# Finer-grained degree and scale-row preparation in the setup stage, and a re-timed split of the normalised features across the scalar, pool and load queues

A Trainium2 kernel in raw Bass, reviewed for correctness before it was run.

## The reference

~~~python
import numpy as np
import jax
import jax.numpy as jnp
def _softmax(x, axis=-1):
    return jax.nn.softmax(x, axis=axis)
def _gelu(x):
    return jax.nn.gelu(x, approximate=True)
def _silu(x):
    return jax.nn.silu(x)
def _sigmoid(x):
    return jax.nn.sigmoid(x)
def _layernorm(x, axis=-1, eps=1e-05):
    m = jnp.mean(x, axis=axis, keepdims=True)
    v = jnp.var(x, axis=axis, keepdims=True)
    return (x - m) / jnp.sqrt(v + eps)
def _scatter_add(tgt, idx, src, axis=0):
    return tgt.at[idx].add(src)
def _segment_sum(src, seg, n):
    return jax.ops.segment_sum(src, seg, n)
kernel_name = 'mk_adj_ffn_d1_adj_r2_8a59fe'
def setup_inputs(seed: int=0):
    np.random.seed(seed)
    _w = jnp.asarray
    def _rec_inputs():
        import jax
        import jax.numpy as jnp
        _gk = jax.random.key(seed)
        x = 7.22e-05 + 1 * jax.random.normal(jax.random.fold_in(_gk, 1), (8, 2048, 128), jnp.float32)
        _w = (1.0 + jnp.arange(2048, dtype=jnp.float32)) ** (-0.5)
        _w = _w / _w.mean()
        _pij = jnp.clip(0.00390625 * _w[:, None] * _w[None, :], 0.0, 1.0)
        _a = jax.random.uniform(jax.random.fold_in(_gk, 2), (2048, 2048)) < _pij
        _a = jnp.logical_or(_a, jnp.swapaxes(_a, -1, -2))
        _a = jnp.logical_or(_a, jnp.eye(2048, dtype=bool))
        _af = _a.astype(jnp.float32)
        _af = _af * jax.random.uniform(jax.random.fold_in(_gk, 3), (2048, 2048), jnp.float32, 0.05, 0.119748)
        adj = _af
        return (x, adj)
    x, adj = _rec_inputs()
    def _L0_gnn_setup():
        import jax, jax.numpy as jnp
        import numpy as np
        B, N, F_IN, F_OUT = (8, 2048, 128, 128)
        key = jax.random.key(seed)
        k1, k2, k3 = jax.random.split(key, 3)
        H = jax.random.normal(k1, (B, N, F_IN), dtype=jnp.float32)
        W = jax.random.normal(k2, (F_IN, F_OUT), dtype=jnp.float32) * (1.0 / np.sqrt(F_IN))
        A = jax.random.normal(k3, (N, N), dtype=jnp.float32) * (1.414 * np.sqrt(2.0 / (N + N)))
        return {'H': H, 'W': W, 'A': A}
    _L0_gnn_all = _L0_gnn_setup()
    _L0_gnn_in = {k: v for k, v in _L0_gnn_all.items() if k in ('W',)}
    del _L0_gnn_all
    def _L0_ffn_setup():
        import jax, jax.numpy as jnp
        import numpy as np
        NUM_EXPERTS = 8
        TOP_K = 2
        B, S, D = (8, 4096, 128)
        def _moe(tokens, router_w, w1, b1, w2, b2):
            N = tokens.shape[0]
            E = router_w.shape[0]
            logits = tokens.astype(jnp.float32) @ router_w.astype(jnp.float32).T
            probs = jax.nn.softmax(logits, axis=-1)
            rw, re = jax.lax.top_k(probs, TOP_K)
            if TOP_K > 1:
                rw = rw / jnp.maximum(rw.sum(-1, keepdims=True), 1e-12)
            rw = rw.astype(tokens.dtype)
            combine = jnp.zeros((N, E), tokens.dtype).at[jnp.arange(N)[:, None], re].set(rw)
            out = tokens
            for e in range(E):
                h = jax.nn.gelu(tokens @ w1[e] + b1[e], approximate=False)
                y = h @ w2[e] + b2[e]
                out = out + combine[:, e:e + 1] * y
            return out
        key = jax.random.key(seed)
        ks = jax.random.split(key, 4)
        scale = 1.0 / np.sqrt(D).astype(np.float32)
        return {'input_embeddings': jax.random.normal(ks[0], (B, S, D), jnp.float32), 'router_w': jax.random.normal(ks[1], (NUM_EXPERTS, D), jnp.float32) * scale, 'w1': jax.random.normal(ks[2], (NUM_EXPERTS, D, D), jnp.float32) * scale, 'b1': jnp.zeros((NUM_EXPERTS, D), jnp.float32), 'w2': jax.random.normal(ks[3], (NUM_EXPERTS, D, D), jnp.float32) * scale, 'b2': jnp.zeros((NUM_EXPERTS, D), jnp.float32)}
    _L0_ffn_all = _L0_ffn_setup()
    _L0_ffn_in = {k: v for k, v in _L0_ffn_all.items() if k in ('router_w', 'w1', 'b1', 'w2', 'b2')}
    del _L0_ffn_all
    return {'x': x, 'adj': adj, 'L0_gnn_W': _L0_gnn_in['W'], 'L0_ffn_router_w': _L0_ffn_in['router_w'], 'L0_ffn_w1': _L0_ffn_in['w1'], 'L0_ffn_b1': _L0_ffn_in['b1'], 'L0_ffn_w2': _L0_ffn_in['w2'], 'L0_ffn_b2': _L0_ffn_in['b2']}
def reference(x, adj, L0_gnn_W, L0_ffn_router_w, L0_ffn_w1, L0_ffn_b1, L0_ffn_w2, L0_ffn_b2):
    import jax
    import jax.numpy as jnp
    def _L0_gnn_ref(H, W, A):
        import jax, jax.numpy as jnp
        import numpy as np
        B, N, F_IN, F_OUT = (8, 2048, 128, 128)
        HW = jnp.einsum('bnf,fo->bno', H, W)
        A_norm = jax.nn.relu((A + A.T) * 0.5)
        D = jnp.sum(A_norm, axis=1)
        D_safe = jnp.where(D > 0, D, 1.0)
        d_inv_sqrt = jnp.where(D > 0, D_safe ** (-0.5), 0.0)
        DAD = d_inv_sqrt[:, None] * A_norm * d_inv_sqrt[None, :]
        L_norm = jnp.eye(N, dtype=H.dtype) - DAD
        out = jnp.einsum('nm,bmo->bno', L_norm, HW)
        return jax.nn.relu(out)
    def _L0_ffn_ref(input_embeddings, router_w, w1, b1, w2, b2):
        import jax, jax.numpy as jnp
        import numpy as np
        NUM_EXPERTS = 8
        TOP_K = 2
        B, S, D = (8, 4096, 128)
        def _moe(tokens, router_w, w1, b1, w2, b2):
            N = tokens.shape[0]
            E = router_w.shape[0]
            logits = tokens.astype(jnp.float32) @ router_w.astype(jnp.float32).T
            probs = jax.nn.softmax(logits, axis=-1)
            rw, re = jax.lax.top_k(probs, TOP_K)
            if TOP_K > 1:
                rw = rw / jnp.maximum(rw.sum(-1, keepdims=True), 1e-12)
            rw = rw.astype(tokens.dtype)
            combine = jnp.zeros((N, E), tokens.dtype).at[jnp.arange(N)[:, None], re].set(rw)
            out = tokens
            for e in range(E):
                h = jax.nn.gelu(tokens @ w1[e] + b1[e], approximate=False)
                y = h @ w2[e] + b2[e]
                out = out + combine[:, e:e + 1] * y
            return out
        b, s, d = input_embeddings.shape
        tokens = input_embeddings.reshape(b * s, d)
        return _moe(tokens, router_w, w1, b1, w2, b2).reshape(b, s, d)
    x = x + _L0_gnn_ref(_layernorm(x, axis=-1), L0_gnn_W, adj)
    x = x + _L0_ffn_ref(_layernorm(x, axis=-1), L0_ffn_router_w, L0_ffn_w1, L0_ffn_b1, L0_ffn_w2, L0_ffn_b2)
    return x
_drawn_inputs = setup_inputs
def setup_inputs(seed=0):
    import zlib
    import numpy as np
    out = dict(_drawn_inputs(seed))
    spreads = {'L0_ffn_b1': (0.0, 0.354), 'L0_ffn_b2': (0.0, 0.1)}
    factors = {}
    for name, (base, spread) in spreads.items():
        noise = np.random.default_rng([zlib.crc32(name.encode()), seed]).standard_normal(out[name].shape)
        drawn = base * np.exp(spread * noise) if base else spread * noise
        out[name] = jnp.asarray(drawn.astype(out[name].dtype))
    for name, factor in factors.items():
        out[name] = (out[name] * factor).astype(out[name].dtype)
    return out
~~~

## The kernel before

This version passed the check below.

Parts that the change does not touch are left out, as marked.

~~~python
import concourse.bass as bass
from concourse import mybir
from contextlib import ExitStack
FP32 = mybir.dt.float32
FP32R = mybir.dt.float32r
U32 = mybir.dt.uint32
ALU = mybir.AluOpType
ACT = mybir.ActivationFunctionType
AX = mybir.AxisListType
P = 128
class Plan:
    pass
def gnn_moe_kernel(nc, x, adj, gnn_w, router_w, w1, b1, w2, b2, out):
    B, N, D = x.shape
    E = router_w.shape[0]
    MB = N // P
    CW = 512
    NC = N // CW
    Q = CW // P
    U = NC * B
    PAIRS = B // 2
    v = Plan()
# ... lines 23 to 26 left out
    v.s_dram = nc.dram_tensor("s_scratch", (NC, P, MB, CW), FP32, kind="Internal").ap()
    v.xn_dram = nc.dram_tensor("xn_scratch", (B, P, MB, D), FP32, kind="Internal").ap()
    v.z_dram = nc.dram_tensor("z_scratch", (U, P, 2, CW), FP32, kind="Internal").ap()
    v.c_dram = nc.dram_tensor("c_scratch", (U, 3 * E, CW), FP32, kind="Internal").ap()
    v.res_dram = nc.dram_tensor("res_scratch", (U, P, CW), FP32, kind="Internal").ap()
    ctx = ExitStack()
    with ctx:
        limit = nc.sbuf_usable_end
        cursor = [nc.sbuf_base]
        def sb(name, shape, dt, at=None):
            c = cursor if at is None else at
            size = 4
# ... lines 39 to 44 left out
        def sem(name):
            return ctx.enter_context(nc.semaphore(name))
        v.banks = [ctx.enter_context(nc.psum_tensor(f"bank{i}", [P, 512], FP32)) for i in range(8)]
# ... lines 48 to 116 left out
        at = [region[4]]
        v.deg_low = sb("deg_low", [P, MB, NC], FP32, at)
        v.deg_up = sb("deg_up", [P, MB, MB], FP32, at)
        v.deg_parts = sb("deg_parts", [P, 2, MB], FP32, at)
        v.deg = sb("deg", [P, MB], FP32, at)
        v.deg_pos = sb("deg_pos", [P, MB], FP32, at)
        v.deg_safe = sb("deg_safe", [P, MB], FP32, at)
        v.deg_root = sb("deg_root", [P, MB], FP32, at)
        v.d_inv = sb("d_inv", [P, MB], FP32, at)
        v.diag_d = sb("diag_d", [P, Q, P], FP32, at)
        assert at[0] <= region[4] + Q * CW * 4, at
        v.w_raw = sb("w_raw", [P, 2, E, P], FP32, [region[4]])
        at = [region[0]]
        v.w1_hi = sb("w1_hi", [P, E, P], FP32R, at)
        v.w1_lo = sb("w1_lo", [P, E, P], FP32R, at)
        v.w2_hi = sb("w2_hi", [P, E, P], FP32R, at)
        v.w2_lo = sb("w2_lo", [P, E, P], FP32R, at)
        v.b2_raw = sb("b2_raw", [2 * E, P], FP32, at)
        v.b2_lo = sb("b2_lo", [E, P], FP32R, at)
# ... lines 136 to 142 left out
        R = v.R = 4
# ... lines 144 to 178 left out
def ln_program(nc, sem, v):
    B, MB, EPS = v.B, v.MB, v.EPS
    HB = MB // 2
# ... lines 182 to 195 left out
    def statistics(dve, b, half, s):
# ... lines 197 to 203 left out
        for m in ms:
            last = dve.bn_aggr(out=v.x_mv[:, m, :], in_=v.x_stats[:, m, :])
        last.then_inc(ln.mv_done, 1)
        dve.wait_ge(ln.mv_done, n + 1)
        dve.tensor_scalar(v.x_var[:, ms[0]:ms[-1] + 1], v.x_mv[:, ms[0]:ms[-1] + 1, 1], EPS, None,
                          ALU.add).then_inc(ln.var_done, 1)
    def root(pool, b, half):
        part = slice(half * HB, (half + 1) * HB)
        wait(pool, ln.done, 2 * b + half - 1)
        pool.wait_ge(ln.var_done, 2 * b + half + 1)
        pool.tensor_tensor(out=v.x_rstd[:, part], in0=v.x_var[:, part], in1=v.neg_half[:, part],
                           op=ALU.pow).then_inc(ln.rstd_done, 1)
    def shift(dve, b, half):
        part = slice(half * HB, (half + 1) * HB)
        dve.wait_ge(ln.rstd_done, 2 * b + half + 1)
        wait(dve, ln.done, 2 * b + half - 1)
        dve.scalar_tensor_tensor(out=v.x_shift[:, part], in0=v.x_mv[:, part, 0], scalar=-1.0, in1=v.x_rstd[:, part],
                                 op0=ALU.mult, op1=ALU.mult).then_inc(ln.shift_done, 1)
    def apply(act, b, half, s):
        raw = 0 if isinstance(b, int) and b < 2 else s
# ... lines 224 to 227 left out
        for i in range(HB):
            m = half * HB + i
            last = act.activation(v.xn_in[half][:, i, :], v.x_raw[raw][:, m, :], ACT.Identity,
                                  bias=v.x_shift[:, m:m + 1], scale=v.x_rstd[:, m:m + 1])
        last.then_inc(ln.done, 1)
    def load(sp, b, half):
        raw = 0 if b < 2 else b % 2
# ... lines 235 to 243 left out
    def high(act, u, half, s):
        act.activation(v.x_hi[2 * s + half][:, :, :], v.xn_in[half][:, :, :], ACT.Copy).then_inc(ln.x_hi_done, 1)
    def low(pool, u, half, s):
        pool.wait_ge(ln.x_hi_done, 2 * u + half + 1)
        pool.tensor_tensor(out=v.x_lo[2 * s + half][:, :, :], in0=v.xn_in[half][:, :, :],
# ... lines 249 to 252 left out
def setup_stage(nc, sem, v):
    B, N, D, E, MB, CW, NC, Q = v.B, v.N, v.D, v.E, v.MB, v.CW, v.NC, v.Q
# ... lines 255 to 271 left out
    d_row_ready = v.d_row_ready = sem("d_row_ready")
    small_in = v.small_in = sem("small_in")
    v.small_loads = 3
    def groups(k):
        out = [("low", k, g, Q * g, min(Q, k + 1 - Q * g)) for g in range(k // Q + 1)]
        out += [("up", k, g, Q * g, min(Q, k - Q * g)) for g in range((k + Q - 1) // Q)]
        return out
    every = [g for k in range(MB) for g in groups(k)]
    last_of_step = [sum(len(groups(kk)) for kk in range(k + 1)) for k in range(MB)]
    LNB = 4
    STATS_AFTER, APPLY_AFTER = (5, 9), (7, 11)
    def low_stores(k):
        whole = (k + 1) // Q
        return [(c0, c1) for c0, c1 in ((1, whole), (whole, whole + 1)) if c1 > c0 >= 1 and c0 * Q <= k]
    def stores_before(k, up_to=None):
        same = [kk for kk in range(k % 2, k, 2)]
        return 16 * sum(len(low_stores(kk)) for kk in same), 16 * sum(kk >= Q for kk in same)
    v.s_stores = [(low_out[i], stores_before(MB + i)[0]) for i in range(2)]
    v.s_stores += [(up_out[i], stores_before(MB + i)[1]) for i in range(2)]
    def sync(sp):
        for k in range(MB):
            s = k % 3
            if k >= 3:
                sp.wait_ge(summed, last_of_step[k - 3])
            sp.dma_start(low[s][:, 0:(k + 1) * P], v.adj[k * P:(k + 1) * P, 0:(k + 1) * P]).then_inc(low_in[s], 16)
            if k:
                sp.dma_start(up[s][:, 0:k, :],
# ... lines 299 to 309 left out
    def gpsimd(pool):
        pool.memset(ident[:, :], 0.0).then_inc(consts_made, 1)
        pool.memset(ones[:, :], 1.0).then_inc(consts_made, 1)
        pool.memset(v.neg_half[:, :], -0.5).then_inc(consts_made, 1)
        for e in range(E):
            pool.memset(v.iota_e[:, :, e:e + 1], float(e)).then_inc(consts_made, 1)
        pool.wait_ge(consts_made, 3 + E)
        pool.affine_select(out=ident[:, :], in_=ident[:, :], compare_op=ALU.not_equal, fill=1.0,
                           base=0, pattern=[[-1, P]], channel_multiplier=1).then_inc(consts_made, 1)
        for b in range(2):
            for half in range(2):
                ln.root(pool, b, half)
            if b == 0:
                for half in range(2):
                    ln.low(pool, 0, half, 0)
        pool.wait_ge(deg_ready, 6)
        pool.tensor_tensor(out=v.deg_root[:, :], in0=v.deg_safe[:, :], in1=v.neg_half[:, :],
                           op=ALU.pow).then_inc(root_ready, 1)
    def scalar(act):
        act.dma_start(v.gnn_w_sb[:, :], v.gnn_w).then_inc(small_in, 16)
        with nc.allow_non_contiguous_dma(reason="small transposed constants"):
            act.dma_start(v.rwt_sb[:, :], v.router_w.rearrange("e d -> d e")).then_inc(small_in, 16)
            act.dma_start(v.b1_sb[:, :], v.b1.rearrange("e h -> h e")).then_inc(small_in, 16)
        for n, (kind, k, g, j0, nj) in enumerate(every):
            act.wait_ge(summed, n + 1)
            owed_low, owed_up = stores_before(k)
            if kind == "low" and g == 1:
                wait(act, low_out[k % 2], owed_low)
            if kind == "up" and g == 0 and k >= Q:
                wait(act, up_out[k % 2], owed_up)
                act.wait_ge(deg_added, k - 2)
            src = v.total[n % 4][:, 0:nj * P]
            if kind == "low":
                dst = s0[:, k, 0:nj * P] if g == 0 else s_low[k % 2][:, j0 * P - CW:(j0 + nj) * P - CW]
                act.activation(dst, src, ACT.Relu, accum_out=v.deg_low[:, k, g:g + 1]).then_inc(relued, 1)
            else:
                dst = s0[:, j0:j0 + nj, k * P:(k + 1) * P] if k < Q else s_up[k % 2][:, j0:j0 + nj, :]
                act.activation(dst, src.rearrange("p (a f) -> p a f", f=P), ACT.Relu).then_inc(relued, 1)
            if n + 1 == last_of_step[k] and k >= Q:
                act.wait_ge(relued, n + 1)
                for c0, c1 in low_stores(k):
                    end = min((k + 1) * P, c1 * CW)
# ... lines 352 to 358 left out
                act.dma_start(v.s_dram[k // Q, :, 0:k, (k % Q) * P:(k % Q + 1) * P],
                              s_up[k % 2][:, 0:k, :]).then_inc(up_out[k % 2], 16)
            if k in APPLY_AFTER and n + 1 == last_of_step[k]:
                b = APPLY_AFTER.index(k)
                for half in range(2):
                    ln.apply(act, b, half, b)
                if b == 0:
                    act.wait_ge(ln.done, 2)
                    for half in range(2):
                        ln.high(act, 0, half, 0)
        for c in range(NC):
            act.wait_ge(d_spread, c + 1)
            act.activation(v.d_row[:, c * CW:(c + 1) * CW], v.banks[4 + c % 2][:, :], ACT.Copy).then_inc(d_row_ready, 1)
    def tensor(pe):
        pe.wait_ge(consts_made, 4 + E)
        for n, (kind, k, g, j0, nj) in enumerate(every):
            s = k % 3
            if (kind, g) == ("low", 0):
                pe.wait_ge(low_in[s], 16 * (k // 3 + 1))
                if k:
                    pe.wait_ge(up_in[s], 16 * len([kk for kk in range(1, k + 1) if kk % 3 == s]))
            if n >= LNB:
                pe.wait_ge(summed, n - LNB + 1)
            bank = v.banks[n % LNB]
            for i in range(nj):
                j = j0 + i
                src = up[s][:, j, :] if kind == "low" and j < k else low[s][:, j * P:(j + 1) * P]
                last = pe.transpose(bank[:, i * P:(i + 1) * P], src, ident[:, :])
            last.then_inc(turned, 1)
        for c in range(NC):
            pe.wait_ge(diag_ready, c + 1)
            if c >= 2:
                pe.wait_ge(d_row_ready, c - 1)
            pe.matmul(v.banks[4 + c % 2][:, :], ones[:, :],
                      v.diag_d[:, :, :].rearrange("p a f -> p (a f)"), start=True, stop=True).then_inc(d_spread, 1)
    def vector(dve):
        dve.memset(v.deg_low[:, :, :], 0.0).then_inc(deg_ready, 1)
        dve.memset(v.deg_up[:, :, :], 0.0).then_inc(deg_ready, 1)
        dve.wait_ge(deg_ready, 2)
        for n, (kind, k, g, j0, nj) in enumerate(every):
            s = k % 3
            dve.wait_ge(turned, n + 1)
            if n >= 4:
                dve.wait_ge(relued, n - 3)
            src = (low[s][:, j0 * P:(j0 + nj) * P] if kind == "low"
                   else up[s][:, j0:j0 + nj, :].rearrange("p a f -> p (a f)"))
            dve.tensor_tensor(out=v.total[n % 4][:, 0:nj * P], in0=v.banks[n % LNB][:, 0:nj * P], in1=src,
                              op=ALU.add).then_inc(summed, 1)
            if kind == "up" and j0 + nj == k:
                dve.wait_ge(relued, n + 1)
                part = s0[:, 0:k, k * P:(k + 1) * P] if k < Q else s_up[k % 2][:, 0:k, :]
                dve.tensor_reduce(out=v.deg_up[:, k, 0:k], in_=part, axis=AX.X, op=ALU.add).then_inc(deg_added, 1)
            if k in STATS_AFTER and n + 1 == last_of_step[k]:
                b = STATS_AFTER.index(k)
                for half in range(2):
                    ln.statistics(dve, b, half, b)
                for half in range(2):
                    ln.shift(dve, b, half)
        dve.wait_ge(relued, len(every))
        dve.wait_ge(deg_added, MB - 1)
        dve.tensor_reduce(out=v.deg_parts[:, 0, :], in_=v.deg_low[:, :, :], axis=AX.X, op=ALU.add)
        dve.tensor_reduce(out=v.deg_parts[:, 1, :], in_=v.deg_up[:, :, :].rearrange("p k j -> p j k"),
                          axis=AX.X, op=ALU.add).then_inc(deg_ready, 1)
        dve.wait_ge(deg_ready, 3)
        dve.tensor_tensor(out=v.deg[:, :], in0=v.deg_parts[:, 0, :], in1=v.deg_parts[:, 1, :], op=ALU.add).then_inc(deg_ready, 1)
        dve.wait_ge(deg_ready, 4)
        dve.tensor_scalar(v.deg_pos[:, :], v.deg[:, :], 0.0, None, ALU.is_gt).then_inc(deg_ready, 1)
        dve.wait_ge(deg_ready, 5)
        dve.tensor_scalar(v.deg_parts[:, 0, :], v.deg_pos[:, :], -1.0, 1.0, ALU.mult, ALU.add).then_inc(safe_step, 1)
        dve.wait_ge(safe_step, 1)
        dve.scalar_tensor_tensor(out=v.deg_safe[:, :], in0=v.deg[:, :], scalar=0.5, in1=v.deg_parts[:, 0, :],
                                 op0=ALU.mult, op1=ALU.add).then_inc(deg_ready, 1)
        dve.wait_ge(root_ready, 1)
        dve.tensor_tensor(out=v.d_inv[:, :], in0=v.deg_root[:, :], in1=v.deg_pos[:, :], op=ALU.mult).then_inc(deg_ready, 1)
        dve.wait_ge(deg_ready, 7)
        for half in range(2):
            dve.tensor_scalar(v.d_col[:, half * MB:(half + 1) * MB], v.d_inv[:, :], -0.5, None, ALU.mult).then_inc(deg_ready, 1)
        for c in range(NC):
            if c:
                dve.wait_ge(d_spread, c)
            dve.tensor_tensor(out=v.diag_d[:, :, :], in0=ident[:, None, :].to_broadcast([P, Q, P]),
                              in1=v.d_inv[:, c * Q:(c + 1) * Q][:, :, None].to_broadcast([P, Q, P]),
                              op=ALU.mult).then_inc(diag_ready, 1)
    stage = Plan()
    stage.sync, stage.gpsimd, stage.tensor, stage.scalar, stage.vector = sync, gpsimd, tensor, scalar, vector
    return stage
def wait(eng, semaphore, n):
    if not isinstance(n, int) or n > 0:
        eng.wait_ge(semaphore, n)
def graph_stage(nc, sem, v):
    B, E, MB, CW, NC, Q, U, PAIRS = v.B, v.E, v.MB, v.CW, v.NC, v.Q, v.U, v.PAIRS
    ident = v.ident
    HB = MB // 2
# ... lines 452 to 488 left out
    v.half_used = half_used
    ROUTE_STEPS = 8
    ln = v.ln
    x_hi_done, x_lo_done = ln.x_hi_done, ln.x_lo_done
    def lows_before(c, r):
        return NC * c + r - 2
    def over_units(eng, body):
        for c in range(NC):
            for s in range(2):
                body(c, 0, s, B * c + s)
            end = PAIRS - (c in (0, NC - 1))
            with eng.Fori(1, end) as p:
                for s in range(2):
                    body(c, p, s, 2 * p + (B * c + s))
            if end < PAIRS:
                for s in range(2):
                    body(c, PAIRS - 1, s, B * (c + 1) - 2 + s)
    def ln_parts(c, u):
        known = isinstance(u, int)
        return c == 0 and not (known and u + 2 >= B), c == 0 and not (known and (u == 0 or u + 1 >= B))
    def sync(sp):
        def load_s(c, r):
            first = (r + c) % NC * Q
            sp.wait_ge(l_lo_done, lows_before(c, r))
            sp.dma_start(v.s_st[:, :, :], v.s_dram[c][:, first:first + Q, :]).then_inc(s_loaded, 16)
        def load_x(c, b, u, half):
            wait(sp, x_lo_done, 2 * u + half - 1)
            for i in range(2):
# ... lines 517 to 519 left out
                             ).then_inc(xn_loaded[half], 16)
        for c, b in ((c, b) for c in range(NC) for b in range(B)):
            u = B * c + b
            if u + 3 < B:
                if u == 0:
                    sp.wait_ge(l_lo_done, 2)
                    sp.wait_ge(l_lo_early, 2)
                for half in range(2):
                    ln.load(sp, u + 3, half)
            for ahead, half in ((1, 1), (2, 0)):
                if B <= u + ahead < U:
                    if u + ahead == B:
                        sp.wait_ge(ln.stored[half], 16 * B)
                    load_x((u + ahead) // B, (u + ahead) % B, u + ahead, half)
            wait(sp, x1_done, u)
            sp.dma_start(v.x_res[:, :, :],
                         v.x[b, c * CW:(c + 1) * CW, :].rearrange("(q p) f -> p q f", p=P)
                         ).then_inc(x_res_in, 16)
            if b % 2 == 0 and c + 1 < NC:
                if u == 0:
                    sp.wait_ge(l_lo_early, 2)
                    for stored, count in v.s_stores:
                        sp.wait_ge(stored, count)
# ... lines 543 to 547 left out
            if u == v.weights_unit - 1:
                sp.wait_ge(half_used, 2 * u)
                sp.wait_ge(l_lo_done, lows_before(NC, 0))
                v.load_weights(sp)
            if u == v.weights_unit + 2:
                v.place_b2_low(sp)
    def tensor(pe):
        def propagate(c, s, u, half, blocks):
# ... lines 556 to 562 left out
            if blocks[-1] == HB - 1:
                last.then_inc(half_used, 1)
        def project(u):
            pe.wait_ge(acc_copied, u + 1)
            wait(pe, x1_done, u)
            for q in range(Q):
                last = pe.matmul(ps_w[:, q * P:(q + 1) * P], v.y_t[:, q * P:(q + 1) * P], v.gnn_w_sb[:, :],
                                 start=True, stop=True)
            last.then_inc(w_done, 1)
        def turn_z(u):
            pe.wait_ge(z_done, u + 1)
            for q in range(Q):
                last = pe.transpose(ps_z[:, q * P:(q + 1) * P], v.z[:, q, :], ident[:, :])
            last.then_inc(zt_done, 1)
        def route(u):
            pe.wait_ge(z_t_done, u + 1)
            wait(pe, logits_copied, u)
            for q in range(Q):
                last = pe.matmul(ps_r[:, q * E:(q + 1) * E], v.z_t[:, q * P:(q + 1) * P], v.rwt_sb[:, :],
                                 start=True, stop=True)
            last.then_inc(logits_done, 1)
        def turn_gate(u):
            pe.wait_ge(gate_done, u + 1)
            wait(pe, gate_copied, u)
            for q in range(Q):
                last = pe.transpose(ps_c[0:3 * E, q * P:(q + 1) * P], v.gate_parts[:, q, :], ident[:, :])
            last.then_inc(gate_turned, 1)
        def body(c, p, s, u):
            known = isinstance(u, int)
            if known and u == 0:
                pe.wait_ge(l_lo_early, 1)
                pe.wait_ge(v.small_in, 16 * v.small_loads)
            elif known and s == 0 and p == 0:
                pe.wait_ge(l_lo_done, lows_before(c + 1, 0))
            pe.wait_ge(x_lo_done, 2 * u + 1)
            wait(pe, acc_copied, u - 1)
            propagate(c, s, u, 0, range(0, Q))
# ... lines 600 to 623 left out
    def scalar(act):
        def l_high(c, r):
            act.wait_ge(l_made, NC * c + r + 1)
            if c >= 2:
                act.wait_ge(half_used, 2 * B * (c - 1))
            src = v.s_st[:, :, :] if c else v.s0[:, r * Q:(r + 1) * Q, :]
            act.activation(v.l_hi[c % 2][:, bass.ds(r * Q, Q), :], src, ACT.Copy).then_inc(l_hi_done, 1)
        def x_high(u, half, s, chunk):
            if chunk:
                act.wait_ge(xn_loaded[half], 32 * u + (32 - 32 * B))
# ... lines 634 to 637 left out
        def copy_acc(u, s):
            act.wait_ge(half_used, 2 * u + 2)
            wait(act, w_done, u)
            act.activation(v.y_t[:, :], acc[s][:, :], ACT.Copy).then_inc(acc_copied, 1)
        def copy_z(u):
            act.wait_ge(zt_done, u + 1)
            wait(act, logits_done, u)
            wait(act, z_lo_done, u)
            act.activation(v.z_t[:, :], ps_z[:, :], ACT.Copy).then_inc(z_t_done, 1)
            wait(act, z_stored, 16 * u)
            act.wait_ge(z_t_done, u + 1)
            act.activation(v.z_hl[:, 0, :], v.z_t[:, :], ACT.Copy).then_inc(z_hi_done, 1)
        def copy_gate(u):
            act.wait_ge(gate_turned, u + 1)
            wait(act, gate_stored, 16 * u)
            act.activation(v.gate_t[:, :], ps_c[0:3 * E, :], ACT.Copy).then_inc(gate_copied, 1)
            act.wait_ge(gate_copied, u + 1)
            act.dma_start(v.c_dram[bass.ds(u, 1)].rearrange("a e n -> (a e) n"), v.gate_t[:, :]).then_inc(gate_stored, 16)
        def store_z(u):
            act.wait_ge(res_done, u + 1)
            act.dma_start(v.res_dram[bass.ds(u, 1)].rearrange("a p n -> (a p) n"),
                          v.res[:, :, :].rearrange("p q f -> p (q f)")).then_inc(res_stored, 16)
            act.wait_ge(z_hi_done, u + 1)
            act.wait_ge(z_lo_done, u + 1)
            act.dma_start(v.z_dram[bass.ds(u, 1)].rearrange("a p h n -> (a p) h n"),
                          v.z_hl[:, :, :].bitcast(FP32)).then_inc(z_stored, 16)
        def exps(u):
            act.wait_ge(shift_done, u + 1)
            act.activation(v.expo[:, :, :], v.shifted[:, :, :], ACT.Exp).then_inc(exp_done, 1)
        for r in range(NC):
            l_high(0, r)
        x_high(1, 0, 1, False)
        def body(c, p, s, u):
            known = isinstance(u, int)
            ln_ahead, ln_late = ln_parts(c, u)
            if not (known and u < 2):
                exps(u - 2)
            if ln_late:
                ln.apply(act, u + 1, 1, 1 - s)
            if not (known and u + 1 >= U):
                x_high(u + 1, 1, 1 - s, c > 0 or (known and u + 1 >= B))
            if ln_ahead:
                ln.apply(act, u + 2, 0, s)
            if not (known and u < 2):
                copy_gate(u - 2)
            if s == 1 and c + 1 < NC:
                l_high(c + 1, p)
            if not (known and u + 2 >= U):
                x_high(u + 2, 0, s, c > 0 or (known and u + 2 >= B))
            if known and u == v.weights_unit:
                v.weights_high(act)
            if not (known and u < 1):
                copy_z(u - 1)
                store_z(u - 1)
            copy_acc(u, s)
        over_units(act, body)
        exps(U - 2)
        copy_gate(U - 2)
# ... lines 696 to 699 left out
    def gpsimd(pool):
        def l_low(c, r):
            pool.wait_ge(l_hi_done, NC * c + r + 1)
            src = v.s_st[:, :, :] if c else v.s0[:, r * Q:(r + 1) * Q, :]
            pool.tensor_tensor(out=v.l_lo[c % 2][:, bass.ds(r * Q, Q), :], in0=src,
                               in1=v.l_hi[c % 2][:, bass.ds(r * Q, Q), :].bitcast(FP32),
                               op=ALU.subtract).then_inc(l_lo_done, 1)
        def rstds(u):
            pool.wait_ge(var_done, u + 1)
            pool.tensor_tensor(out=v.rstd[:, :], in0=v.var_eps[:, :], in1=v.neg_half[:, 0:Q],
                               op=ALU.pow).then_inc(rstd_done, 1)
        l_low(0, 1)
        for stored, count in v.s_stores:
            pool.wait_ge(stored, count)
        l_low(0, 3)
        ln.low(pool, 1, 0, 1)
        def body(c, p, s, u):
            known = isinstance(u, int)
            ln_ahead, ln_late = ln_parts(c, u)
            if ln_ahead:
                ln.root(pool, u + 2, 0)
            if not (known and u + 1 >= U):
                ln.low(pool, u + 1, 1, 1 - s)
            if not (known and u < 1):
                rstds(u - 1)
            if not (known and u + 2 >= U):
                ln.low(pool, u + 2, 0, s)
            if ln_ahead:
                ln.root(pool, u + 2, 1)
            if s == 1 and c + 1 < NC:
                l_low(c + 1, p)
            if known and u == v.weights_unit:
                v.weights_low(pool)
        over_units(pool, body)
        rstds(U - 1)
    def vector(dve):
        def make_l(c, r):
            if c:
                dve.wait_ge(s_loaded, 16 * (NC * (c - 1) + r + 1))
            group = v.s_st if c else v.s0[:, r * Q:(r + 1) * Q, :]
            for j in range(Q):
# ... lines 741 to 743 left out
            if isinstance(r, int) and r == 0:
                last.then_inc(l_scaled, 1)
                dve.wait_ge(l_scaled, c + 1)
                for j in range(Q):
                    part = group[:, j, j * P:(j + 1) * P]
                    last = dve.tensor_tensor(out=part, in0=part, in1=ident[:, :], op=ALU.add)
            last.then_inc(l_made, 1)
        def l_low_early(r):
            dve.wait_ge(l_hi_done, r + 1)
            dve.tensor_tensor(out=v.l_lo[0][:, r * Q:(r + 1) * Q, :], in0=v.s0[:, r * Q:(r + 1) * Q, :],
                              in1=v.l_hi[0][:, r * Q:(r + 1) * Q, :].bitcast(FP32), op=ALU.subtract).then_inc(l_lo_early, 1)
        def mid(u):
# ... lines 756 to 758 left out
            dve.scalar_tensor_tensor(out=v.x1[:, :, :].rearrange("p q f -> p (q f)"), in0=ps_w[:, :], scalar=0.0,
                                     in1=v.x_res[:, :, :].rearrange("p q f -> p (q f)"),
                                     op0=ALU.max, op1=ALU.add).then_inc(x1_done, 1)
            dve.wait_ge(x1_done, u + 1)
            for q in range(Q):
                last = dve.bn_stats(out=v.stats[:, q, :], in_=v.x1[:, q, :])
            dve.drain()
            for q in range(Q):
                last = dve.bn_aggr(out=v.mv[:, q, :], in_=v.stats[:, q, :])
            last.then_inc(mv_done, 1)
            dve.wait_ge(mv_done, u + 1)
            dve.tensor_scalar(v.var_eps[:, :], v.mv[:, :, 1], v.EPS, None, ALU.add).then_inc(var_done, 1)
            dve.wait_ge(rstd_done, u + 1)
            wait(dve, zt_done, u)
            for q in range(Q):
                last = dve.tensor_scalar(v.z[:, q, :], v.x1[:, q, :], v.mv[:, q, 0:1], v.rstd[:, q:q + 1],
                                         ALU.subtract, ALU.mult)
            last.then_inc(z_done, 1)
            dve.wait_ge(z_done, u + 1)
            wait(dve, res_stored, 16 * u)
            dve.tensor_tensor(out=v.res[:, :, :], in0=v.x1[:, :, :], in1=v.z[:, :, :], op=ALU.add).then_inc(res_done, 1)
        def z_low(u):
            dve.wait_ge(z_hi_done, u + 1)
            dve.tensor_tensor(out=v.z_hl[:, 1, :], in0=v.z_t[:, :], in1=v.z_hl[:, 0, :].bitcast(FP32),
                              op=ALU.subtract).then_inc(z_lo_done, 1)
        def gates_first(u):
# ... lines 785 to 791 left out
            for q in range(Q):
                last = dve.max_index(out=v.top_idx[:, q, :], in_max=v.top_val[:, q, :], in_values=logits[:, q, :])
            last.then_inc(idx_done, 1)
            wait(dve, exp_done, u)
            dve.tensor_tensor(out=v.shifted[:, :, :], in0=logits[:, :, :], in1=v.top_val[:, :, 0:1].to_broadcast([P, Q, E]),
                              op=ALU.subtract).then_inc(shift_done, 1)
        def gates_second(u):
# ... lines 799 to 807 left out
            dve.tensor_tensor(out=v.is_top[:, :, :], in0=v.is_1st[:, :, :], in1=v.is_2nd[:, :, :],
                              op=ALU.add).then_inc(route_step, 1)
            dve.wait_ge(exp_done, u + 1)
            dve.tensor_reduce(out=v.sum_all[:, :], in_=v.expo[:, :, :], axis=AX.X, op=ALU.add)
            dve.wait_ge(route_step, first + 4)
            dve.tensor_tensor(out=v.picked[:, :, :], in0=v.expo[:, :, :], in1=v.is_top[:, :, :],
                              op=ALU.mult).then_inc(route_step, 1)
            dve.wait_ge(route_step, first + 5)
            dve.tensor_reduce(out=v.sum_top[:, :], in_=v.picked[:, :, :], axis=AX.X, op=ALU.add).then_inc(route_step, 1)
            dve.wait_ge(route_step, first + 6)
            dve.scalar_tensor_tensor(out=v.guarded[:, :], in0=v.sum_all[:, :], scalar=1e-12, in1=v.sum_top[:, :],
                                     op0=ALU.mult, op1=ALU.max).then_inc(route_step, 1)
            dve.wait_ge(route_step, first + 7)
            dve.reciprocal(v.inv_top[:, :], v.guarded[:, :]).then_inc(route_step, 1)
            dve.wait_ge(route_step, first + 8)
            gate, high, low = (v.gate_parts[:, :, i * E:(i + 1) * E] for i in range(3))
            wait(dve, gate_turned, u)
            dve.tensor_tensor(out=gate, in0=v.picked[:, :, :],
                              in1=v.inv_top[:, :, None].to_broadcast([P, Q, E]), op=ALU.mult).then_inc(gate_step, 1)
            dve.wait_ge(gate_step, 2 * u + 1)
            dve.tensor_copy(high.bitcast(FP32R), gate).then_inc(gate_step, 1)
            dve.wait_ge(gate_step, 2 * u + 2)
            dve.tensor_tensor(out=low.bitcast(FP32R), in0=gate, in1=high, op=ALU.subtract).then_inc(gate_done, 1)
        dve.wait_ge(v.deg_ready, 9)
        dve.wait_ge(v.d_row_ready, 1)
        make_l(0, 0)
        make_l(0, 1)
        l_low_early(0)
        make_l(0, 2)
        make_l(0, 3)
        l_low_early(2)
        dve.wait_ge(v.d_row_ready, NC)
        def body(c, p, s, u):
            known = isinstance(u, int)
            ln_ahead, ln_late = ln_parts(c, u)
            if ln_late:
                ln.shift(dve, u + 1, 1)
            if ln_ahead:
                ln.statistics(dve, u + 2, 0, s)
            if not (known and u < 2):
                gates_second(u - 2)
            if ln_ahead:
# ... lines 850 to 868 left out
def expert_stage(nc, sem, v):
    B, E, CW, NC, Q, U, PAIRS, R = v.B, v.E, v.CW, v.NC, v.Q, v.U, v.PAIRS, v.R
# ... lines 871 to 873 left out
    LAG = 3
# ... lines 875 to 899 left out
    def weights_high(act):
        for i, high in enumerate((v.w1_hi, v.w2_hi)):
            act.wait_ge(weights_in[i], 16)
            act.activation(high[:, :, :], v.w_raw[:, i, :, :], ACT.Copy).then_inc(w_hi_made, 1)
        act.wait_ge(b2_in, 32)
        act.activation(v.b2_parts[0:2 * E, :], v.b2_raw[:, :], ACT.Copy).then_inc(w_hi_made, 1)
    def weights_low(pool):
        for i, (high, low) in enumerate(((v.w1_hi, v.w1_lo), (v.w2_hi, v.w2_lo))):
# ... lines 908 to 916 left out
    v.load_weights, v.weights_high, v.weights_low, v.place_b2_low = load_weights, weights_high, weights_low, place_b2_low
    def over_units(eng, body):
        for s in range(2):
            body(0, s, s)
# ... lines 921 to 923 left out
    def sync(sp):
        def body(h, s, u):
            if not isinstance(u, int):
                u = sp.snap(u)
# ... lines 928 to 933 left out
            for half in range(2):
                first = half * E // 2
                wait(sp, gated_done, E * u - 2 * E + first + E // 2 if not isinstance(u, int) or u >= 2 else 0)
                sp.dma_start(v.c_all[s][:, first:first + E // 2, :],
                             unit_gates[:, first:first + E // 2, :].rearrange(
# ... lines 939 to 944 left out
            for rows, part in (((0, 2 * E), (E, 3 * E)), ((2 * E, 3 * E), (E, 2 * E))):
                sp.dma_start(v.c_parts[s][rows[0]:rows[1], :].bitcast(FP32),
                             unit_gates[:, part[0]:part[1], :].rearrange("a e n -> (a e) n")).then_inc(c_in[s], 16)
            wait(sp, fin_done, u - 1)
            sp.dma_start(v.r_e[s][:, :],
# ... lines 950 to 967 left out
    def tensor(pe):
        def up_product(s, u, e):
# ... lines 970 to 975 left out
            pe.matmul(ps_h[k][:, :], v.w1_hi[:, e, :], v.z_e[s][:, 1, :], start=False, stop=False)
            pe.matmul(ps_h[k][:, :], v.w1_lo[:, e, :], v.z_e[s][:, 0, :], start=False, stop=True).then_inc(h_done, 1)
        def down_product(s, u, e):
            t = E * u + e
# ... lines 980 to 986 left out
            pe.matmul(ps_o[s][:, :], v.w2_hi[:, e, :], lo[:, :], start=False, stop=False)
            pe.matmul(ps_o[s][:, :], v.w2_lo[:, e, :], hi[:, :], start=False, stop=(e == E - 1)).then_inc(o_done, 1)
        def turn_out(u):
            pe.wait_ge(ot_copied, u + 1)
            wait(pe, fin_done, u)
            for q in range(Q):
                last = pe.transpose(ps_t[:, q * P:(q + 1) * P], v.o_t[:, q * P:(q + 1) * P], v.ident[:, :])
            last.then_inc(o_turned, 1)
        pe.wait_ge(w_hi_made, 3)
        pe.wait_ge(w_lo_made, 3)
        pe.wait_ge(b2_placed, 16)
        def body(h, s, u):
            known = isinstance(u, int)
            for e in range(E):
# ... lines 1001 to 1011 left out
    def scalar(act):
# ... lines 1013 to 1018 left out
        def high(u, e):
            t = E * u + e
            act.wait_ge(gated_done, t + 1)
            wait(act, o_done, t - R + 1)
            act.activation(v.g_hi[e % R][:, :], v.gated[e % R][:, :], ACT.Copy).then_inc(hi_done, 1)
        def copy_out(u, s):
            act.wait_ge(o_done, E * u + E)
# ... lines 1026 to 1074 left out
_INS = ["x", "adj", "L0_gnn_W", "L0_ffn_router_w", "L0_ffn_w1", "L0_ffn_b1", "L0_ffn_w2", "L0_ffn_b2"]
def kernel(**inputs):
# ... lines 1077 to 1081 left out
    for name in _INS:
        a = np.ascontiguousarray(inputs[name])
        arrays[f"in_{name}"] = a
        args.append(nc.dram_tensor(f"in_{name}", a.shape, mybir.dt.from_np(a.dtype), kind="ExternalInput").ap())
    args.append(nc.dram_tensor("out", inputs["x"].shape, FP32, kind="ExternalOutput").ap())
# ... lines 1087 to 1090 left out
~~~

## The change

The change shortens the path from the adjacency pass to the first graph product. Row sums are taken per group as groups arrive. The inverse root of the degrees is split so that the first chunk's scale row is spread early. Three `diag_d` buffers and four PSUM banks let the remaining rows follow behind the first Laplacian block. In the unit loop, both halves of unit u+1's high and low parts are now made in body u, with the chunk loads moved to match and an explicit `last` flag replacing the bound tests.

~~~diff
--- before.py
+++ after.py
@@ -122,9 +122,9 @@
         v.deg_pos = sb("deg_pos", [P, MB], FP32, at)
         v.deg_safe = sb("deg_safe", [P, MB], FP32, at)
         v.deg_root = sb("deg_root", [P, MB], FP32, at)
         v.d_inv = sb("d_inv", [P, MB], FP32, at)
-        v.diag_d = sb("diag_d", [P, Q, P], FP32, at)
+        v.diag_d = [sb(f"diag_d{i}", [P, Q, P], FP32, at) for i in range(3)]
         assert at[0] <= region[4] + Q * CW * 4, at
         v.w_raw = sb("w_raw", [P, 2, E, P], FP32, [region[4]])
         at = [region[0]]
         v.w1_hi = sb("w1_hi", [P, E, P], FP32R, at)
@@ -277,8 +277,10 @@
         out += [("up", k, g, Q * g, min(Q, k - Q * g)) for g in range((k + Q - 1) // Q)]
         return out
     every = [g for k in range(MB) for g in groups(k)]
     last_of_step = [sum(len(groups(kk)) for kk in range(k + 1)) for k in range(MB)]
+    def ups_until(k):
+        return sum(kind == "up" and kk <= k for kind, kk, _, _, _ in every)
     LNB = 4
     STATS_AFTER, APPLY_AFTER = (5, 9), (7, 11)
     def low_stores(k):
         whole = (k + 1) // Q
@@ -322,10 +324,11 @@
             if b == 0:
                 for half in range(2):
                     ln.low(pool, 0, half, 0)
         pool.wait_ge(deg_ready, 6)
-        pool.tensor_tensor(out=v.deg_root[:, :], in0=v.deg_safe[:, :], in1=v.neg_half[:, :],
-                           op=ALU.pow).then_inc(root_ready, 1)
+        for part in (slice(0, Q), slice(Q, MB)):
+            pool.tensor_tensor(out=v.deg_root[:, part], in0=v.deg_safe[:, part], in1=v.neg_half[:, part],
+                               op=ALU.pow).then_inc(root_ready, 1)
     def scalar(act):
         act.dma_start(v.gnn_w_sb[:, :], v.gnn_w).then_inc(small_in, 16)
         with nc.allow_non_contiguous_dma(reason="small transposed constants"):
             act.dma_start(v.rwt_sb[:, :], v.router_w.rearrange("e d -> d e")).then_inc(small_in, 16)
@@ -336,9 +339,9 @@
             if kind == "low" and g == 1:
                 wait(act, low_out[k % 2], owed_low)
             if kind == "up" and g == 0 and k >= Q:
                 wait(act, up_out[k % 2], owed_up)
-                act.wait_ge(deg_added, k - 2)
+                act.wait_ge(deg_added, ups_until(k - 2))
             src = v.total[n % 4][:, 0:nj * P]
             if kind == "low":
                 dst = s0[:, k, 0:nj * P] if g == 0 else s_low[k % 2][:, j0 * P - CW:(j0 + nj) * P - CW]
                 act.activation(dst, src, ACT.Relu, accum_out=v.deg_low[:, k, g:g + 1]).then_inc(relued, 1)
@@ -365,11 +368,13 @@
                 if b == 0:
                     act.wait_ge(ln.done, 2)
                     for half in range(2):
                         ln.high(act, 0, half, 0)
-        for c in range(NC):
+        def copy_d_row(c):
             act.wait_ge(d_spread, c + 1)
-            act.activation(v.d_row[:, c * CW:(c + 1) * CW], v.banks[4 + c % 2][:, :], ACT.Copy).then_inc(d_row_ready, 1)
+            act.activation(v.d_row[:, c * CW:(c + 1) * CW], v.banks[4 + c][:, :], ACT.Copy).then_inc(d_row_ready, 1)
+        v.copy_d_row = copy_d_row
+        copy_d_row(0)
     def tensor(pe):
         pe.wait_ge(consts_made, 4 + E)
         for n, (kind, k, g, j0, nj) in enumerate(every):
             s = k % 3
@@ -386,16 +391,26 @@
                 last = pe.transpose(bank[:, i * P:(i + 1) * P], src, ident[:, :])
             last.then_inc(turned, 1)
         for c in range(NC):
             pe.wait_ge(diag_ready, c + 1)
-            if c >= 2:
-                pe.wait_ge(d_row_ready, c - 1)
-            pe.matmul(v.banks[4 + c % 2][:, :], ones[:, :],
-                      v.diag_d[:, :, :].rearrange("p a f -> p (a f)"), start=True, stop=True).then_inc(d_spread, 1)
+            pe.matmul(v.banks[4 + c][:, :], ones[:, :],
+                      v.diag_d[c % 3][:, :, :].rearrange("p a f -> p (a f)"), start=True, stop=True).then_inc(d_spread, 1)
     def vector(dve):
+        def make_diag(c):
+            if c >= 3:
+                dve.wait_ge(d_spread, c - 2)
+            dve.tensor_tensor(out=v.diag_d[c % 3][:, :, :], in0=ident[:, None, :].to_broadcast([P, Q, P]),
+                              in1=v.d_inv[:, c * Q:(c + 1) * Q][:, :, None].to_broadcast([P, Q, P]),
+                              op=ALU.mult).then_inc(diag_ready, 1)
+        v.make_diag = make_diag
         dve.memset(v.deg_low[:, :, :], 0.0).then_inc(deg_ready, 1)
         dve.memset(v.deg_up[:, :, :], 0.0).then_inc(deg_ready, 1)
         dve.wait_ge(deg_ready, 2)
+        def add_rows(n):
+            _, k, g, j0, nj = every[n]
+            dve.wait_ge(relued, n + 1)
+            part = s0[:, j0:j0 + nj, k * P:(k + 1) * P] if k < Q else s_up[k % 2][:, j0:j0 + nj, :]
+            dve.tensor_reduce(out=v.deg_up[:, k, j0:j0 + nj], in_=part, axis=AX.X, op=ALU.add).then_inc(deg_added, 1)
         for n, (kind, k, g, j0, nj) in enumerate(every):
             s = k % 3
             dve.wait_ge(turned, n + 1)
             if n >= 4:
@@ -403,20 +418,18 @@
             src = (low[s][:, j0 * P:(j0 + nj) * P] if kind == "low"
                    else up[s][:, j0:j0 + nj, :].rearrange("p a f -> p (a f)"))
             dve.tensor_tensor(out=v.total[n % 4][:, 0:nj * P], in0=v.banks[n % LNB][:, 0:nj * P], in1=src,
                               op=ALU.add).then_inc(summed, 1)
-            if kind == "up" and j0 + nj == k:
-                dve.wait_ge(relued, n + 1)
-                part = s0[:, 0:k, k * P:(k + 1) * P] if k < Q else s_up[k % 2][:, 0:k, :]
-                dve.tensor_reduce(out=v.deg_up[:, k, 0:k], in_=part, axis=AX.X, op=ALU.add).then_inc(deg_added, 1)
+            if n and every[n - 1][0] == "up":
+                add_rows(n - 1)
             if k in STATS_AFTER and n + 1 == last_of_step[k]:
                 b = STATS_AFTER.index(k)
                 for half in range(2):
                     ln.statistics(dve, b, half, b)
                 for half in range(2):
                     ln.shift(dve, b, half)
-        dve.wait_ge(relued, len(every))
-        dve.wait_ge(deg_added, MB - 1)
+        add_rows(len(every) - 1)
+        dve.wait_ge(deg_added, ups_until(MB - 1))
         dve.tensor_reduce(out=v.deg_parts[:, 0, :], in_=v.deg_low[:, :, :], axis=AX.X, op=ALU.add)
         dve.tensor_reduce(out=v.deg_parts[:, 1, :], in_=v.deg_up[:, :, :].rearrange("p k j -> p j k"),
                           axis=AX.X, op=ALU.add).then_inc(deg_ready, 1)
         dve.wait_ge(deg_ready, 3)
@@ -428,18 +441,20 @@
         dve.wait_ge(safe_step, 1)
         dve.scalar_tensor_tensor(out=v.deg_safe[:, :], in0=v.deg[:, :], scalar=0.5, in1=v.deg_parts[:, 0, :],
                                  op0=ALU.mult, op1=ALU.add).then_inc(deg_ready, 1)
         dve.wait_ge(root_ready, 1)
-        dve.tensor_tensor(out=v.d_inv[:, :], in0=v.deg_root[:, :], in1=v.deg_pos[:, :], op=ALU.mult).then_inc(deg_ready, 1)
+        dve.tensor_tensor(out=v.d_inv[:, 0:Q], in0=v.deg_root[:, 0:Q], in1=v.deg_pos[:, 0:Q],
+                          op=ALU.mult).then_inc(deg_ready, 1)
         dve.wait_ge(deg_ready, 7)
+        make_diag(0)
+        dve.wait_ge(root_ready, 2)
+        dve.tensor_tensor(out=v.d_inv[:, Q:MB], in0=v.deg_root[:, Q:MB], in1=v.deg_pos[:, Q:MB],
+                          op=ALU.mult).then_inc(deg_ready, 1)
+        dve.wait_ge(deg_ready, 8)
         for half in range(2):
             dve.tensor_scalar(v.d_col[:, half * MB:(half + 1) * MB], v.d_inv[:, :], -0.5, None, ALU.mult).then_inc(deg_ready, 1)
-        for c in range(NC):
-            if c:
-                dve.wait_ge(d_spread, c)
-            dve.tensor_tensor(out=v.diag_d[:, :, :], in0=ident[:, None, :].to_broadcast([P, Q, P]),
-                              in1=v.d_inv[:, c * Q:(c + 1) * Q][:, :, None].to_broadcast([P, Q, P]),
-                              op=ALU.mult).then_inc(diag_ready, 1)
+        make_diag(1)
+        make_diag(2)
     stage = Plan()
     stage.sync, stage.gpsimd, stage.tensor, stage.scalar, stage.vector = sync, gpsimd, tensor, scalar, vector
     return stage
 def wait(eng, semaphore, n):
@@ -494,16 +509,17 @@
         return NC * c + r - 2
     def over_units(eng, body):
         for c in range(NC):
             for s in range(2):
-                body(c, 0, s, B * c + s)
+                body(c, 0, s, B * c + s, False)
             end = PAIRS - (c in (0, NC - 1))
             with eng.Fori(1, end) as p:
                 for s in range(2):
-                    body(c, p, s, 2 * p + (B * c + s))
+                    body(c, p, s, 2 * p + (B * c + s), False)
             if end < PAIRS:
                 for s in range(2):
-                    body(c, PAIRS - 1, s, B * (c + 1) - 2 + s)
+                    u = B * (c + 1) - 2 + s
+                    body(c, PAIRS - 1, s, u, u == U - 1)
     def ln_parts(c, u):
         known = isinstance(u, int)
         return c == 0 and not (known and u + 2 >= B), c == 0 and not (known and (u == 0 or u + 1 >= B))
     def sync(sp):
@@ -525,13 +541,14 @@
                     sp.wait_ge(l_lo_done, 2)
                     sp.wait_ge(l_lo_early, 2)
                 for half in range(2):
                     ln.load(sp, u + 3, half)
-            for ahead, half in ((1, 1), (2, 0)):
-                if B <= u + ahead < U:
-                    if u + ahead == B:
+            if B <= u + 1 < U:
+                if u + 1 == B:
+                    for half in range(2):
                         sp.wait_ge(ln.stored[half], 16 * B)
-                    load_x((u + ahead) // B, (u + ahead) % B, u + ahead, half)
+                for half in range(2):
+                    load_x((u + 1) // B, (u + 1) % B, u + 1, half)
             wait(sp, x1_done, u)
             sp.dma_start(v.x_res[:, :, :],
                          v.x[b, c * CW:(c + 1) * CW, :].rearrange("(q p) f -> p q f", p=P)
                          ).then_inc(x_res_in, 16)
@@ -586,9 +603,9 @@
             wait(pe, gate_copied, u)
             for q in range(Q):
                 last = pe.transpose(ps_c[0:3 * E, q * P:(q + 1) * P], v.gate_parts[:, q, :], ident[:, :])
             last.then_inc(gate_turned, 1)
-        def body(c, p, s, u):
+        def body(c, p, s, u, last):
             known = isinstance(u, int)
             if known and u == 0:
                 pe.wait_ge(l_lo_early, 1)
                 pe.wait_ge(v.small_in, 16 * v.small_loads)
@@ -663,28 +680,33 @@
                           v.z_hl[:, :, :].bitcast(FP32)).then_inc(z_stored, 16)
         def exps(u):
             act.wait_ge(shift_done, u + 1)
             act.activation(v.expo[:, :, :], v.shifted[:, :, :], ACT.Exp).then_inc(exp_done, 1)
-        for r in range(NC):
-            l_high(0, r)
-        x_high(1, 0, 1, False)
-        def body(c, p, s, u):
+        l_high(0, 0)
+        v.copy_d_row(1)
+        v.copy_d_row(2)
+        l_high(0, 1)
+        v.copy_d_row(3)
+        l_high(0, 2)
+        l_high(0, 3)
+        def body(c, p, s, u, last):
             known = isinstance(u, int)
             ln_ahead, ln_late = ln_parts(c, u)
+            chunk = c > 0 or (known and u + 1 >= B)
             if not (known and u < 2):
                 exps(u - 2)
+            if not last:
+                x_high(u + 1, 0, 1 - s, chunk)
             if ln_late:
                 ln.apply(act, u + 1, 1, 1 - s)
-            if not (known and u + 1 >= U):
-                x_high(u + 1, 1, 1 - s, c > 0 or (known and u + 1 >= B))
+            if not last:
+                x_high(u + 1, 1, 1 - s, chunk)
             if ln_ahead:
                 ln.apply(act, u + 2, 0, s)
             if not (known and u < 2):
                 copy_gate(u - 2)
             if s == 1 and c + 1 < NC:
                 l_high(c + 1, p)
-            if not (known and u + 2 >= U):
-                x_high(u + 2, 0, s, c > 0 or (known and u + 2 >= B))
             if known and u == v.weights_unit:
                 v.weights_high(act)
             if not (known and u < 1):
                 copy_z(u - 1)
@@ -711,20 +733,20 @@
         l_low(0, 1)
         for stored, count in v.s_stores:
             pool.wait_ge(stored, count)
         l_low(0, 3)
-        ln.low(pool, 1, 0, 1)
-        def body(c, p, s, u):
+        def body(c, p, s, u, last):
             known = isinstance(u, int)
             ln_ahead, ln_late = ln_parts(c, u)
+            if not last:
+                ln.low(pool, u + 1, 0, 1 - s)
             if ln_ahead:
                 ln.root(pool, u + 2, 0)
-            if not (known and u + 1 >= U):
                 ln.low(pool, u + 1, 1, 1 - s)
             if not (known and u < 1):
                 rstds(u - 1)
-            if not (known and u + 2 >= U):
-                ln.low(pool, u + 2, 0, s)
+            if not (last or ln_ahead):
+                ln.low(pool, u + 1, 1, 1 - s)
             if ln_ahead:
                 ln.root(pool, u + 2, 1)
             if s == 1 and c + 1 < NC:
                 l_low(c + 1, p)
@@ -827,18 +849,19 @@
             dve.wait_ge(gate_step, 2 * u + 1)
             dve.tensor_copy(high.bitcast(FP32R), gate).then_inc(gate_step, 1)
             dve.wait_ge(gate_step, 2 * u + 2)
             dve.tensor_tensor(out=low.bitcast(FP32R), in0=gate, in1=high, op=ALU.subtract).then_inc(gate_done, 1)
-        dve.wait_ge(v.deg_ready, 9)
+        dve.wait_ge(v.deg_ready, 10)
         dve.wait_ge(v.d_row_ready, 1)
         make_l(0, 0)
+        v.make_diag(3)
         make_l(0, 1)
         l_low_early(0)
         make_l(0, 2)
         make_l(0, 3)
         l_low_early(2)
         dve.wait_ge(v.d_row_ready, NC)
-        def body(c, p, s, u):
+        def body(c, p, s, u, last):
             known = isinstance(u, int)
             ln_ahead, ln_late = ln_parts(c, u)
             if ln_late:
                 ln.shift(dve, u + 1, 1)
~~~

## The check

The check is the build for the chip, then a run in the instruction-level simulator with its race detector on. The run must end, and the outputs must be finite and agree with the reference within bounds. The ways it can end:

A. it passes
B. a data race: two accesses to the same memory (SBUF, PSUM or DRAM) that nothing orders, a PSUM bank conflict among them
C. a semaphore race: a wait that different increments can meet, or an increment or clear that is not ordered with a wait and can change what the wait sees
D. deadlock or hang: instructions wait on each other for ever, whether the build finds the cycle, the simulator stops, or the run times out
E. NaN or inf turns up in an output or on the way
F. wrong values: finite, but they differ from the reference by more than the check allows
G. a read of memory that was never written or still holds another tile's data, or an access out of bounds
H. the build refuses the kernel: no space, an operand or instruction that the hardware rules do not allow, or a check of the builder such as low-precision accumulation
I. the chip stops the program with an error

## The review, before the run

Sizes used throughout: MB=16, Q=4, NC=4, B=8, U=32.

**PSUM banks 4–7 against early graph work (least trust).** `l_high(0, 0)` now runs before `copy_d_row(1)` to `copy_d_row(3)`. So `pe.wait_ge(l_lo_early, 1)` no longer implies that ACT has read banks 5, 6 and 7. The first PE write after it is `propagate` of unit 0 into `acc[0]`. If `acc[0]` were bank 5, 6 or 7, this would race. Its bank assignment is in the part left out. Banks 0–3 are safe, because DVE finished reading them before `l_lo_early`. Bank 4 is safe through `d_row_ready, 1`. `acc[1]` needs `x_lo_done` 3, which follows `x_high(1, 0)` in ACT body 0, after every copy. `ps_w`, `ps_z`, `ps_r` and `ps_c` all wait behind `acc_copied`. `ones` is exposed the same way if it shares bytes with the first two groups of `l_hi[0]` or `l_lo[0]`. Nothing shown suggests that.

**`diag_d` space and reuse.** The small tiles take 1728 bytes and three buffers take 6144, so 7872 of 8192. The assert holds. Only c=3 reuses a buffer, and `dve.wait_ge(d_spread, c - 2)` waits for matmul 0.

The region is written again no earlier than the first S-chunk load, behind `l_lo_early` 2. That needs `l_hi_done` 3, so `l_high(0, 2)`, which follows `copy_d_row(3)` and its wait on `d_spread` 4. PE's last read of `diag_d[0]` is therefore ordered.

**Start-up cycle.** DVE runs `make_l(0, 0)`, then `make_diag(3)`, which needs only `d_spread` 1. PE then reaches `d_spread` 4 without needing ACT. ACT's alternating waits on `l_made` 1, `d_spread` 2 and 3, `l_made` 2, `d_spread` 4 are all met in order. No cycle.

**`deg_ready`.** Memsets 2, then 3, 4, 5, 6, the two parts of `d_inv` 7 and 8, `d_col` 9 and 10. The graph stage waits for 10. `root_ready` is 1 then 2, from Pool alone. Each `d_inv` slice is waited for before its diag reads it.

**Row sums.** There are 4+8+12+12 = 36 up groups, one `deg_added` each. `ups_until(k - 2)` protects `s_up[k % 2]`. `add_rows(n - 1)` waits for `relued` n, whose sum DVE has already issued. The last group is an up group, so the closing call waits for `relued` of every group, which also covers `deg_low`. The column slices tile 0..k-1.

**High and low order.** Setup makes (0,0) and (0,1). Body u makes (u+1,0) and (u+1,1). The `2 * u + half + 1` counts still match on ACT and Pool, ending at 64.
- `s` becomes `1 - s` for u+1 on both engines.
- For c=0, `apply(u+1, 1)` stands before its `x_high`. `apply(u+2, 0)` comes after `x_high(u+1, 0)` and needs `low(u+1, 0)`, now first in Pool body u.
- Pool makes `low(u+1, 1)` exactly once: in the `ln_ahead` branch, or after `rstds`.
- `rstds(u - 1)` depends on the product of unit u-1, not on `low(u+1, 1)`. No cycle.
- `last` is true only for u=31. `chunk` turns true at u=7, when unit 8 is first needed.

**SP loads.** At u=7 both `ln.stored` counts are waited for, then both halves of unit 8 load. `load_x(u+1, half)` waits for `low(u, half)` in Pool body u-1. The S loads in the same iteration wait on `l_low` from an earlier body. `xn_loaded` is still 32 per unit, and a later load cannot start before the earlier one was consumed.

**Interfaces.** All four graph bodies take `last`. `v.copy_d_row` and `v.make_diag` keep the engine of the setup closure. The cross-stage waits point to one continuous program per engine, so this works.

**Numerics.** Same sums and products, only split by columns. `deg_up` is zeroed first.

A 83%, B 9%, C 1%, D 3%, E 0.5%, F 1%, G 1%, H 1%, I 0.5%.

Forecast: A.

## The result

The version passed the check.

## Why

The version passed the build and the simulator run with its race detector on. The sizes are MB=16, Q=4, NC=4, B=8, U=32.

**Row sums.** ACT rewrites `s_up[k % 2]` only after `act.wait_ge(deg_added, ups_until(k - 2))`. `deg_added` now rises once per up group, 4+8+12+12 = 36 times. For k=15, `ups_until(13)` is 28. The old number, k - 2 = 13, would be met by the first up group of k=9, so this wait would no longer cover the groups of step k-2; what would be left is `act.wait_ge(summed, n + 1)`, for a sum that DVE issues after those reductions. `add_rows(n - 1)` waits for `relued` n, whose sum DVE has already issued. When ACT waits on `deg_added` for step k, the groups of step k-2 are already behind DVE, so no cycle forms. Group 36 is the last entry of `every`, and the closing `add_rows` waits for every relu, which also covers `deg_low`.

**Scale-row buffers.** Three `diag_d` tiles and 1728 bytes of small tiles make 7872 of 8192, under the assert. Only `make_diag(3)` reuses a tile, behind `dve.wait_ge(d_spread, c - 2)`, that is, matmul 0. The matmuls lost their wait on `d_row_ready` but write `v.banks[4 + c]`, four different banks. With `4 + c % 2` kept, matmul 2 could have overwritten bank 4 while ACT copied it.

**Split inverse root.** `root_ready` 1 covers columns 0 to 3 and 2 covers the rest. `d_inv` takes `deg_ready` 7 and 8, and `d_col` takes 9 and 10. The graph stage waits for 10. A wait left at 9 would not have covered the second half of `d_col`.

**Start-up order.** DVE reaches `v.make_diag(3)` after `make_l(0, 0)` and needs only `d_spread` 1. PE's four matmuls have no wait of their own on ACT; the fourth needs ACT's `copy_d_row(0)` through DVE's wait on `d_row_ready` 1, which comes before ACT's waits listed next. ACT needs in turn `l_made` 1, `d_spread` 2 and 3, `l_made` 2 and `d_spread` 4, and each can arrive. With `make_diag(3)` placed after `l_low_early(2)`, DVE would wait for `l_hi_done` 3 while ACT sat in `v.copy_d_row(3)`: a deadlock.

**Unit loop.** Body u makes (u+1, 0) and then (u+1, 1) on ACT and on Pool, with slot `1 - s`, so the running counts `2 * u + half + 1` still match. Pool makes `low(u+1, 1)` once, under `if ln_ahead:` or under `if not (last or ln_ahead):`. Making it in both places would have added one extra `x_lo_done` in each such body, so the later counts would have run ahead. `last` is true only at u=31. On SP, `load_x` for unit u+1 is held back by the waits on `x_lo_done`, and at u=7 both `ln.stored` counts are waited for first.

**Not settled by the printed code.** ACT may still be reading banks 5 to 7 when PE starts unit 0 after `pe.wait_ge(l_lo_early, 1)`. Bank 4 is covered by `d_row_ready` 1. The bank of `acc[0]` and most of the body of `propagate` are in left-out lines. The run found no conflict there, but does not show whether the bank choice or a wait prevents it. The later tenants of region 4 other than `w_raw`, the place of `ones`, and the slot waits inside `x_high` and `ln.apply` are also in left-out lines.

No run with any of these parts changed is shown; the slips above are not run.

## On a chip

No chip run is shown, and whether the change saves time is not run. The Trainium skill's SBUF page says that a VectorE instruction with two SBUF inputs and a GpSimd instruction that reads SBUF exclude each other for the whole instruction. The second Pool `pow` may therefore block, or be blocked by, the first `d_inv` product or `make_diag(0)`, which would cost time but not correctness.

## The review in hindsight

The forecast was right. The deciding steps were the counts: 36 up groups against `ups_until`, `deg_ready` up to 10, one reuse among three `diag_d` buffers, and the walk through ACT's alternating waits at start-up. Each closed a suspicion with a line of code.

It also picked the proper weak point. It saw that `l_high(0, 0)` before `copy_d_row(1)` takes away the earlier guarantee that ACT had copied every scale row (then in banks 4 and 5, now in 4 to 7) before the first Laplacian block, and it said the bank of `acc[0]` was left out.

One real flaw: "The region is written again no earlier than the first S-chunk load" is stated as fact. The printed code shows `v.w_raw` placed at `region[4]`, but the other tenants of that region are in left-out lines. It should have been marked as an assumption, as the bank of `acc[0]` was. The ordering worked out after it, through `l_hi_done` 3 and `d_spread` 4, is correct if the assumption holds.

## What to carry to other kernels

When one reduction is split into several, recount every wait on its semaphore: a number that meant "steps" must become a number of groups, as `deg_added, ups_until(k - 2)` does here. When part of a setup loop moves behind the first work of the next stage, list what the old order guaranteed for free, above all which PSUM banks were already read, and check what now orders each, or what other memory has taken its place. The Trainium skill's PSUM page tells to guard by bank and quadrant, not by address.
